# DIN attention kernel: four-slot rings and longer loop body, layer-2 split choice, in-place PSUM tanh, products read from PSUM, the fourth mix batch on GpSimd, retuned lags

A Trainium2 kernel in raw Bass, reviewed for correctness before it was run.

## The reference

~~~python
import numpy as np
import jax
import jax.numpy as jnp
def _softmax(x, axis=-1):
    return jax.nn.softmax(x, axis=axis)
def _gelu(x):
    return jax.nn.gelu(x, approximate=True)
def _silu(x):
    return jax.nn.silu(x)
def _sigmoid(x):
    return jax.nn.sigmoid(x)
def _layernorm(x, axis=-1, eps=1e-05):
    m = jnp.mean(x, axis=axis, keepdims=True)
    v = jnp.var(x, axis=axis, keepdims=True)
    return (x - m) / jnp.sqrt(v + eps)
def _scatter_add(tgt, idx, src, axis=0):
    return tgt.at[idx].add(src)
def _segment_sum(src, seg, n):
    return jax.ops.segment_sum(src, seg, n)
kernel_name = 'mk_rec_standalone_d1_rec_r8_ede5ce'
def setup_inputs(seed: int=0):
    np.random.seed(seed)
    _w = jnp.asarray
    def _rec_inputs():
        import jax
        import jax.numpy as jnp
        _rk = jax.random.key(seed)
        r_mask = jax.random.randint(jax.random.fold_in(_rk, 1), (512, 200), 0, 2, jnp.int32)
        return r_mask
    r_mask = _rec_inputs()
    def _L0_rec_setup():
        import jax, jax.numpy as jnp
        import numpy as np
        B, S, D = (512, 200, 64)
        POS_DIM = 2
        H1, H2 = (80, 40)
        NEG_INF = -1000000000.0
        key = jax.random.key(seed)
        ks = jax.random.split(key, 12)
        scale = lambda fan_in: 1.0 / np.sqrt(fan_in)
        return {'sequence_emb': jax.random.normal(ks[0], (B, S, D), dtype=jnp.float32), 'target_emb': jax.random.normal(ks[1], (B, D), dtype=jnp.float32), 'mask': jax.random.randint(ks[2], (B, S), 0, 2, dtype=jnp.int32), 'pos_emb': jax.random.normal(ks[3], (S, POS_DIM), dtype=jnp.float32) * 0.02, 'proj_w': jax.random.normal(ks[4], (D + POS_DIM, D), dtype=jnp.float32) * scale(D + POS_DIM), 'proj_b': jnp.zeros((D,), dtype=jnp.float32), 'w1': jax.random.normal(ks[5], (4 * D, H1), dtype=jnp.float32) * scale(4 * D), 'b1': jnp.zeros((H1,), dtype=jnp.float32), 'w2': jax.random.normal(ks[6], (H1, H2), dtype=jnp.float32) * scale(H1), 'b2': jnp.zeros((H2,), dtype=jnp.float32), 'w3': jax.random.normal(ks[7], (H2, 1), dtype=jnp.float32) * scale(H2), 'b3': jnp.zeros((1,), dtype=jnp.float32)}
    _L0_rec_all = _L0_rec_setup()
    _L0_rec_in = {k: v for k, v in _L0_rec_all.items() if k in ('sequence_emb', 'target_emb', 'pos_emb', 'proj_w', 'proj_b', 'w1', 'b1', 'w2', 'b2', 'w3', 'b3')}
    del _L0_rec_all
    return {'r_mask': r_mask, 'L0_rec_sequence_emb': _L0_rec_in['sequence_emb'], 'L0_rec_target_emb': _L0_rec_in['target_emb'], 'L0_rec_pos_emb': _L0_rec_in['pos_emb'], 'L0_rec_proj_w': _L0_rec_in['proj_w'], 'L0_rec_proj_b': _L0_rec_in['proj_b'], 'L0_rec_w1': _L0_rec_in['w1'], 'L0_rec_b1': _L0_rec_in['b1'], 'L0_rec_w2': _L0_rec_in['w2'], 'L0_rec_b2': _L0_rec_in['b2'], 'L0_rec_w3': _L0_rec_in['w3'], 'L0_rec_b3': _L0_rec_in['b3']}
def reference(r_mask, L0_rec_sequence_emb, L0_rec_target_emb, L0_rec_pos_emb, L0_rec_proj_w, L0_rec_proj_b, L0_rec_w1, L0_rec_b1, L0_rec_w2, L0_rec_b2, L0_rec_w3, L0_rec_b3):
    import jax
    import jax.numpy as jnp
    def _L0_rec_ref(sequence_emb, target_emb, mask, pos_emb, proj_w, proj_b, w1, b1, w2, b2, w3, b3):
        import jax, jax.numpy as jnp
        import numpy as np
        B, S, D = (512, 200, 64)
        POS_DIM = 2
        H1, H2 = (80, 40)
        NEG_INF = -1000000000.0
        tgt = jnp.broadcast_to(target_emb[:, None, :], (B, S, D))
        pos = jnp.broadcast_to(pos_emb[None, :, :], (B, S, POS_DIM))
        tgt = jnp.concatenate([tgt, pos], axis=-1) @ proj_w + proj_b
        din = jnp.concatenate([tgt, sequence_emb, tgt - sequence_emb, tgt * sequence_emb], axis=-1)
        h = jax.nn.sigmoid(din @ w1 + b1)
        h = jax.nn.sigmoid(h @ w2 + b2)
        score = (h @ w3 + b3)[..., 0]
        score = jnp.where(mask == 0, jnp.float32(NEG_INF), score)
        attn = jax.nn.softmax(score, axis=-1)
        return jnp.einsum('bs,bsd->bd', attn, sequence_emb)
    y = _L0_rec_ref(L0_rec_sequence_emb, L0_rec_target_emb, r_mask, L0_rec_pos_emb, L0_rec_proj_w, L0_rec_proj_b, L0_rec_w1, L0_rec_b1, L0_rec_w2, L0_rec_b2, L0_rec_w3, L0_rec_b3)
    return y
_drawn_inputs = setup_inputs
def setup_inputs(seed=0):
    import zlib
    import numpy as np
    out = dict(_drawn_inputs(seed))
    spreads = {'L0_rec_proj_b': (0.0, 2.0), 'L0_rec_b1': (0.0, 2.0), 'L0_rec_b2': (0.0, 2.0)}
    factors = {'L0_rec_pos_emb': 64.0}
    for name, (base, spread) in spreads.items():
        noise = np.random.default_rng([zlib.crc32(name.encode()), seed]).standard_normal(out[name].shape)
        drawn = base * np.exp(spread * noise) if base else spread * noise
        out[name] = jnp.asarray(drawn.astype(out[name].dtype))
    for name, factor in factors.items():
        out[name] = (out[name] * factor).astype(out[name].dtype)
    return out
~~~

## The kernel before

This version passed the check below.

~~~python
import concourse.bass as bass
from concourse import mybir
from contextlib import ExitStack
def din_attention_program(nc, r_mask, seq, target, pos_emb, proj_w, proj_b, w1, b1, w2, b2, w3, b3, out):
    fp32 = mybir.dt.float32
    fp32r = mybir.dt.float32r
    i32 = mybir.dt.int32
    ALU = mybir.AluOpType
    ACT = mybir.ActivationFunctionType
    AX = mybir.AxisListType
    B, S, D = seq.shape
    H1, H2 = w2.shape
    POS = pos_emb.shape[1]
    P = 128
    Q = B // P
    BLK = 12
    TRI = 3
    K2 = BLK // TRI
    NBLK = -(-S // BLK)
    LASTN = S - (NBLK - 1) * BLK
    NTRI = -(-S // TRI)
    SPAD = NBLK * BLK
    NEG_INF = -1000000000.0
    LOWEST = -3.0e38
    BODY = 3 * BLK
    LOOP0 = 32
    TURNS = (S - LOOP0) // BODY
    LOOP1 = LOOP0 + TURNS * BODY
    END = S + 34
    SEQ_LAG, PROD_LAG, L1_LAG, ADD_LAG, HID_LAG, LO_LAG, L2_LAG, H2_LAG, L3_LAG = 1, 2, 4, 5, 6, 7, 9, 10, 12
    ROWS_LAG, TR_LAG, SOFT_LAG, EXP_LAG = 24, 25, 26, 28
    MIX_LAG = (28, 29, 30)
    VMIX_LAG = 29
    SUM_LAG = (31, 33, 35, 37)
    LAST_SUM_LAG = (30, 31, 32, 30)
    SPLIT = (1, 2)
    NSPLIT = len(SPLIT)
    WMUL_LAG, WADD_LAG = -4, -3
    NCLEAR = 4
    FIRST = 4
    LATE_SLOT = 6
    MASK_SLOT = 14
    NX, NZ, NH, NG = 6, 3, 6, 2
    RING = 3
    seq_v = seq.rearrange("(p q) s d -> p q s d", q=Q)
    mask_v = r_mask.rearrange("(p q) s -> p q s", q=Q)
    tgt_v = target.rearrange("(p q) d -> p q d", q=Q)
    out_v = out.rearrange("(p q) d -> p q d", q=Q)
    ctx = ExitStack()
    with ctx:
        ctx.enter_context(nc.allow_non_contiguous_dma(reason="a few small vectors and the transposed position table"))
        def sb(name, shape, dt=fp32):
            return ctx.enter_context(nc.sbuf_tensor(name, shape, dt))
        def ps(name):
            return ctx.enter_context(nc.psum_tensor(name, [P, 512], fp32))
        def sem(name):
            return ctx.enter_context(nc.semaphore(name))
        seq_sb = [sb(f"seq_sb{r}", [P, Q, BLK, D]) for r in range(RING)]
        mask_i = sb("mask_i", [P, Q, S], i32)
        tgt_sb = sb("tgt_sb", [P, Q, D])
        pos_t = sb("pos_t", [POS, S])
        proj_t2 = sb("proj_t2", [D, 2, D])
        proj_p2 = sb("proj_p2", [POS, 2, D])
        proj_b2 = sb("proj_b2", [P, 1])
        w1_sb = sb("w1_sb", [P, 4, H1])
        w1a, w1b, w1c, w1d = (w1_sb[:, n, :] for n in range(4))
        b1_sb = sb("b1_sb", [H1, 1])
        w2_raw = sb("w2_raw", [H1, H2])
        b2_3 = sb("b2_3", [TRI * H2, 1])
        w3_raw = sb("w3_raw", [H2, 1])
        b3_sb = sb("b3_sb", [BLK, 1])
        ident = sb("ident", [P, P])
        ones = sb("ones", [P, BLK])
        w_add = sb("w_add", [P, 2, H1])
        w_tgt = sb("w_tgt", [P, H1])
        tgt_t = sb("tgt_t", [D, 512])
        T2 = sb("T2", [P, 512])
        P_t = sb("P_t", [D, S])
        w_mul = sb("w_mul", [P, SPAD])
        U = sb("U", [H1, 512])
        V = sb("V", [P, SPAD])
        w2h = sb("w2h", [H1, TRI, H2])
        w2s = sb("w2s", [P, TRI, TRI * H2])
        w2p = sb("w2p", [P, TRI, 2, TRI * H2], fp32r)
        w3s = sb("w3s", [P, K2, BLK])
        w3p = sb("w3p", [P, K2, 2, BLK], fp32r)
        w3h = sb("w3h", [H2, 1])
        bias2 = sb("bias2", [TRI * H2, 1])
        bias3 = sb("bias3", [2 * BLK, 1])
        keep = sb("keep", [P, Q, S])
        sunk = sb("sunk", [P, Q, S])
        W = [sb(f"W{r}", [P, BLK, H1]) for r in range(RING)]
        Vb = [sb(f"Vb{r}", [P, BLK]) for r in range(RING)]
        X = [sb(f"X{r}", [P, 512]) for r in range(NX)]
        Z = [sb(f"Z{r}", [H1, 512]) for r in range(NZ)]
        Hid = [sb(f"Hid{r}", [P, 512]) for r in range(NH)]
        Hhi = {r: sb(f"Hhi{r}", [P, 512], fp32r) for r in range(NH) if r % TRI in SPLIT}
        Hlo = {r: sb(f"Hlo{r}", [P, 512], fp32r) for r in range(NH) if r % TRI in SPLIT}
        G = [sb(f"G{r}", [P, 512]) for r in range(NG)]
        Ghi = [sb(f"Ghi{r}", [P, 512], fp32r) for r in range(NG)]
        Glo = [sb(f"Glo{r}", [P, 512], fp32r) for r in range(NG)]
        rows = sb("rows", [P, 512])
        masked = sb("masked", [P, Q, BLK + 1])
        shifted = sb("shifted", [P, Q, BLK + 1])
        new_max = sb("new_max", [P, Q, 1])
        E = sb("E", [P, Q, BLK + 1])
        mix = sb("mix", [P, Q, BLK + 1, D + 1])
        acc = sb("acc", [P, Q, D + 1])
        inv = sb("inv", [P, Q, 1])
        result = sb("result", [P, Q, D])
        pT = [ps(f"pT{i}") for i in range(2)]
        pL1 = [ps(f"pL1{i}") for i in range(2)]
        pL2 = [ps(f"pL2{i}") for i in range(2)]
        pL3 = ps("pL3")
        pSc = ps("pSc")
        s_seq = [sem(f"seq_loaded{r}") for r in range(RING)]
        s_seq0 = sem("first_steps_loaded")
        s_tgt = sem("target_loaded")
        s_proj = sem("projection_loaded")
        s_w1 = sem("w1_loaded")
        s_small = sem("first_biases_loaded")
        s_w2 = sem("w2_loaded")
        s_late = sem("w3_and_biases_loaded")
        s_mask = sem("mask_loaded")
        s_keep = sem("mask_factors")
        s_zero = sem("w3_cleared")
        s_clear = sem("hidden_cleared")
        s_set = sem("gpsimd_setup")
        s_pset = sem("tensor_setup")
        s_vset = sem("vector_setup")
        s_aset = sem("scalar_setup")
        s_tr = sem("pair_transposed")
        s_copy = sem("seq_copied")
        s_prod = sem("product_written")
        s_wp = sem("split_step")
        s_w = sem("weights_built")
        s_wstep = sem("weights_step")
        s_l1 = sem("layer1_done")
        s_add = sem("targets_added")
        s_hid = sem("hidden1_done")
        s_lo = sem("hidden1_split")
        s_l2 = sem("layer2_done")
        s_g = sem("hidden2_done")
        s_glo = sem("hidden2_split")
        s_l3 = sem("layer3_done")
        s_rows = sem("rows_copied")
        s_sc = sem("scores_transposed")
        s_read = sem("scores_read")
        s_soft = sem("softmax_step")
        s_exp = sem("exp_done")
        s_mix = sem("mix_done")
        s_vmix = sem("mix_done_by_vector")
        s_sum = sem("block_summed")
        s_fin = sem("final_step")
        s_out = sem("output_stored")
        SOFT = 5
        WSTEP = 2
        MIX = len(MIX_LAG)
        VMIX = 2 + Q - MIX
        FROM_1 = {"scalar": (s_hid, s_exp), "tensor": (s_l1, s_sc), "gpsimd": (s_mix,), "vector": (s_read, s_sum, s_vmix)}
        def start_from_1(eng, name):
            for s in FROM_1[name]:
                eng.sem_inc(s, 1)
        def base(s):
            return 1 if any(s is x for group in FROM_1.values() for x in group) else 0
        def wait(eng, s, first, t, per_turn):
            if isinstance(t, int):
                if first > 0:
                    eng.wait_ge(s, base(s) + first)
            else:
                eng.wait_ge(s, t * per_turn + (base(s) + first))
        def run(eng, slot, first=0):
            for tau in range(first, LOOP0):
                slot(tau, 0)
            with eng.Fori(0, TURNS) as t:
                for tau in range(LOOP0, LOOP0 + BODY):
                    slot(tau, t)
            for tau in range(LOOP1, END):
                slot(tau, 0)
        def block_at(tau, lag):
            c, r = divmod(tau - lag, BLK)
            return c if r == 0 and 0 <= c < NBLK else None
        def block_to_sum(tau, q):
            c, last = block_at(tau, SUM_LAG[q]), block_at(tau, LAST_SUM_LAG[q])
            if last is not None and last >= NBLK - 2:
                return last
            return c if c is not None and c < NBLK - 2 else None
        def pool_batches(c):
            return Q // 2 if c == NBLK - 1 else MIX
        def steps_of(c):
            return LASTN if c == NBLK - 1 else BLK
        N_PROJ, N_W1, N_SMALL, N_LATE = 3, 2, 3, 2 * TRI + 2
        block = ctx.enter_context(nc.Block())
        @block.sync
        def _(sp):
            sp.dma_start(tgt_sb[:, :, :], tgt_v).then_inc(s_tgt, 16)
            sp.dma_start(proj_t2[:, :, :], proj_w[0:D, :].unsqueeze(1).to_broadcast([D, 2, D])).then_inc(s_proj, 16)
            sp.dma_start(w1_sb[0:D, :, :], w1.rearrange("(n d) h -> d n h", d=D)).then_inc(s_w1, 16)
            for h in range(2):
                sp.dma_start(proj_b2[h * D:(h + 1) * D, :], proj_b.rearrange("(d a) -> d a", a=1))\
                  .then_inc(s_small, 16)
            sp.dma_start(b1_sb[:, :], b1.rearrange("(h a) -> h a", a=1)).then_inc(s_small, 16)
            sp.dma_start(w2_raw[:, :], w2).then_inc(s_w2, 16)
            sp.dma_start(w3_raw[:, :], w3).then_inc(s_late, 16)
            sp.dma_start(seq_sb[0][:, :, FIRST:BLK, :], seq_v[:, :, FIRST:BLK, :]).then_inc(s_seq[0], 16)
            sp.wait_ge(s_zero, 1)
            for g in range(TRI):
                sp.dma_start(w3s[g * H2:(g + 1) * H2, :, :].rearrange("h k c -> h (k c)")[:, g::BLK + TRI],
                             w3.to_broadcast([H2, K2])).then_inc(s_late, 16)
            for g in range(TRI):
                sp.dma_start(b2_3[g * H2:(g + 1) * H2, :], b2.rearrange("(h a) -> h a", a=1)).then_inc(s_late, 16)
            sp.dma_start(b3_sb[:, :], b3.rearrange("(a b) -> a b", a=1).to_broadcast([BLK, 1])).then_inc(s_late, 16)
            sp.dma_start(mask_i[:, :, :], mask_v).then_inc(s_mask, 16)
            for c in range(1, RING):
                sp.dma_start(seq_sb[c][:, :, :, :], seq_v[:, :, c * BLK:(c + 1) * BLK, :]).then_inc(s_seq[c], 16)
            for c in range(RING, NBLK):
                wait(sp, s_mix, MIX * (c - RING + 1), 0, 0)
                wait(sp, s_vmix, VMIX * (c - RING + 1), 0, 0)
                n = steps_of(c)
                sp.dma_start(seq_sb[c % RING][:, :, 0:n, :], seq_v[:, :, c * BLK:c * BLK + n, :])\
                  .then_inc(s_seq[c % RING], 16)
            sp.wait_ge(s_fin, 2)
            sp.dma_start(out_v, result[:, :, :]).then_inc(s_out, 16)
            sp.wait_ge(s_out, 16)
        @block.scalar
        def _(act):
            start_from_1(act, "scalar")
            act.dma_start(proj_p2[:, :, :], proj_w[D:D + POS, :].unsqueeze(1).to_broadcast([POS, 2, D]))\
               .then_inc(s_proj, 16)
            act.dma_start(pos_t[:, :], pos_emb.rearrange("s j -> j s")).then_inc(s_proj, 16)
            act.dma_start(w1_sb[D:2 * D, :, :], w1.rearrange("(n d) h -> d n h", d=D)).then_inc(s_w1, 16)
            act.dma_start(seq_sb[0][:, :, 0:FIRST, :], seq_v[:, :, 0:FIRST, :]).then_inc(s_seq0, 16)
            act.wait_ge(s_clear, 1)
            for part in list(Hhi.values())[:len(Hhi) // 2]:
                nc.scalar.activation(part[:, :], Hid[0][:, :], ACT.Copy)
            act.wait_ge(s_pset, 3)
            act.wait_ge(s_small, 16 * N_SMALL)
            nc.scalar.activation(T2[:, :], pL1[1][:, :], ACT.Identity, bias=proj_b2[:, 0:1]).then_inc(s_aset, 1)
            def slot(tau, t):
                g = tau - SEQ_LAG
                if 0 <= g < S:
                    h = g % 2 * D
                    if g % 2 == 0:
                        wait(act, s_tr, g // 2 + 1, t, BODY // 2)
                    wait(act, s_l1, g - NX + 1, t, BODY)
                    nc.scalar.activation(X[g % NX][h:h + D, :], pT[g // 2 % 2][h:h + D, :], ACT.Copy)\
                      .then_inc(s_copy, 1)
                g = tau - HID_LAG
                if 0 <= g < S:
                    wait(act, s_add, g + 1, t, BODY)
                    wait(act, s_l2, g - NH + 1, t, BODY)
                    for part in (Hid, Hhi) if g % TRI in SPLIT else (Hid,):
                        last = nc.scalar.activation(part[g % NH][0:H1, :], Z[g % NZ][:, :], ACT.Tanh, scale=0.5)
                    last.then_inc(s_hid, 1)
                g = tau - H2_LAG
                if 0 <= g < S and (g % TRI == TRI - 1 or g == S - 1):
                    k = g // TRI
                    wait(act, s_l2, g + 1, t, BODY)
                    wait(act, s_l3, k - NG + 1, t, BODY // TRI)
                    for part in (G, Ghi):
                        nc.scalar.activation(part[k % NG][0:TRI * H2, :], pL2[k % 2][0:TRI * H2, :], ACT.Tanh,
                                             scale=0.5, bias=bias2[:, 0:1]).then_inc(s_g, 1)
                c = block_at(tau, ROWS_LAG)
                if c is not None:
                    wait(act, s_l3, min(K2 * (c + 1), NTRI), t, BODY // TRI)
                    wait(act, s_sc, c, t, BODY // BLK)
                    nc.scalar.activation(rows[0:2 * BLK, :], pL3[0:2 * BLK, :], ACT.Identity, bias=bias3[:, 0:1])\
                      .then_inc(s_rows, 1)
                c = block_at(tau, EXP_LAG)
                if c is not None:
                    wait(act, s_soft, SOFT * c + 4, t, SOFT * BODY // BLK)
                    wait(act, s_mix, MIX * c, t, MIX * BODY // BLK)
                    wait(act, s_vmix, VMIX * c, t, VMIX * BODY // BLK)
                    n = steps_of(c) + 1
                    nc.scalar.activation(E[:, :, 0:n], shifted[:, :, 0:n], ACT.Exp).then_inc(s_exp, 1)
            for tau in range(L1_LAG):
                slot(tau, 0)
            for part in list(Hhi.values())[len(Hhi) // 2:]:
                nc.scalar.activation(part[:, :], Hid[0][:, :], ACT.Copy)
            for tau in range(L1_LAG, HID_LAG):
                slot(tau, 0)
            act.wait_ge(s_clear, 2)
            act.wait_ge(s_set, 3)
            for tau in range(HID_LAG, H2_LAG):
                slot(tau, 0)
            act.wait_ge(s_vset, 8)
            run(act, slot, H2_LAG)
        @block.tensor
        def _(pe):
            start_from_1(pe, "tensor")
            pe.wait_ge(s_tgt, 16)
            pe.wait_ge(s_set, 2)
            for q in range(Q):
                last = nc.tensor.transpose(pL1[0][0:D, q * P:(q + 1) * P], tgt_sb[:, q, :], ident[:, :])
            last.then_inc(s_pset, 1)
            pe.wait_ge(s_proj, 16 * N_PROJ)
            nc.tensor.matmul(pL2[0][:, 0:S], proj_p2[:, :, :].rearrange("k a m -> k (a m)"), pos_t[:, :],
                             start=True, stop=True).then_inc(s_pset, 1)
            pe.wait_ge(s_vset, 2)
            nc.tensor.matmul(pL1[1][:, :], proj_t2[:, :, :].rearrange("k a m -> k (a m)"), tgt_t[:, :],
                             start=True, stop=True).then_inc(s_pset, 1)
            pe.wait_ge(s_vset, 3)
            nc.tensor.matmul(pL2[1][0:H1, 0:S], w_tgt[0:D, :], P_t[:, :], start=True, stop=True).then_inc(s_pset, 1)
            def slot(tau, t):
                if tau == LATE_SLOT + 1:
                    pe.wait_ge(s_vset, 7)
                    nc.tensor.matmul(pL3[0:TRI * H2, 0:1], w2h[:, :, :].rearrange("k a m -> k (a m)"), ones[0:H1, 0:1],
                                     start=True, stop=True).then_inc(s_pset, 1)
                    nc.tensor.matmul(pSc[0:BLK, 0:1], ones[0:H2, :], w3h[:, :], start=True, stop=True)\
                      .then_inc(s_pset, 1)
                if tau % 2 == 0 and tau < S:
                    p, c, i = tau // 2, tau // BLK, tau % BLK
                    if tau == 0:
                        pe.wait_ge(s_seq0, 16)
                    if i == (FIRST if c == 0 and isinstance(t, int) else 0):
                        wait(pe, s_seq[c % RING], 16 * (c // RING + 1), t, 16)
                    wait(pe, s_copy, 2 * (p - 2) + 2, t, BODY)
                    for q in range(Q):
                        last = nc.tensor.transpose(
                            pT[p % 2][:, q * P:(q + 1) * P],
                            seq_sb[c % RING][:, q, i:i + 2, :].rearrange("p s d -> p (s d)"), ident[:, :])
                    last.then_inc(s_tr, 1)
                g = tau - L2_LAG
                if 0 <= g < S:
                    k, j = divmod(g, TRI)
                    if j in SPLIT:
                        wait(pe, s_lo, k * NSPLIT + SPLIT.index(j) + 1, t, NSPLIT * BODY // TRI)
                    else:
                        wait(pe, s_hid, g + 1, t, BODY)
                    if j == 0:
                        wait(pe, s_g, 2 * (k - 1), t, 2 * BODY // TRI)
                    r = g % NH
                    parts = [(w2s[:, j, :], Hid[r])] if j not in SPLIT else \
                        [(w2p[:, j, 0, :], Hhi[r]), (w2p[:, j, 1, :], Hhi[r]), (w2p[:, j, 0, :], Hlo[r])]
                    for n, (w, hid) in enumerate(parts):
                        last = nc.tensor.matmul(pL2[k % 2][0:TRI * H2, :], w, hid[:, :],
                                                start=(j == 0 and n == 0),
                                                stop=((j == TRI - 1 or g == S - 1) and n == len(parts) - 1))
                    last.then_inc(s_l2, 1)
                g = tau - L1_LAG
                if 0 <= g < S:
                    if g % BLK == 0:
                        wait(pe, s_w, g // BLK + 1, t, BODY // BLK)
                    wait(pe, s_prod, g + 1, t, BODY)
                    wait(pe, s_add, g - 1, t, BODY)
                    nc.tensor.matmul(pL1[g % 2][0:H1, :], W[g // BLK % RING][:, g % BLK, :], X[g % NX][:, :],
                                     start=True, stop=True).then_inc(s_l1, 1)
                g = tau - L3_LAG
                if 0 <= g < S and (g % TRI == TRI - 1 or g == S - 1):
                    k = g // TRI
                    j = k % K2
                    wait(pe, s_glo, k + 1, t, BODY // TRI)
                    if j == 0:
                        wait(pe, s_rows, k // K2, t, BODY // BLK)
                    w = w3p[:, j, :, :].rearrange("k a m -> k (a m)")
                    nc.tensor.matmul(pL3[0:2 * BLK, :], w, Ghi[k % NG][:, :], start=(j == 0), stop=False)
                    nc.tensor.matmul(pL3[0:2 * BLK, :], w, Glo[k % NG][:, :], start=False,
                                     stop=(j == K2 - 1 or g == S - 1)).then_inc(s_l3, 1)
                c = block_at(tau, TR_LAG)
                if c is not None:
                    wait(pe, s_rows, c + 1, t, BODY // BLK)
                    wait(pe, s_read, c, t, BODY // BLK)
                    for q in range(Q):
                        last = nc.tensor.transpose(pSc[:, q * P:(q + 1) * P], rows[:, q * P:(q + 1) * P], ident[:, :])
                    last.then_inc(s_sc, 1)
            for tau in range(4):
                slot(tau, 0)
            pe.wait_ge(s_aset, 1)
            pe.wait_ge(s_vset, 4)
            nc.tensor.matmul(pL2[0][0:H1, :], w_tgt[0:D, :], T2[0:D, :], start=True, stop=True).then_inc(s_pset, 1)
            run(pe, slot, 4)
        @block.gpsimd
        def _(pool):
            start_from_1(pool, "gpsimd")
            nc.gpsimd.memset(ident[:, :], 0.0).then_inc(s_set, 1)
            nc.gpsimd.memset(ones[:, :], 1.0)
            pool.wait_ge(s_set, 1)
            nc.gpsimd.affine_select(out=ident[:, :], in_=ident[:, :], compare_op=ALU.not_equal, fill=1.0, base=0,
                                    pattern=[[-1, P]], channel_multiplier=1).then_inc(s_set, 1)
            nc.gpsimd.memset(acc[:, :, :], 0.0)
            nc.gpsimd.memset(rows[:, :], 0.0)
            for part in Hid[NCLEAR:] + G:
                nc.gpsimd.memset(part[:, :], 0.0)
            for part in Ghi:
                last = nc.gpsimd.memset(part[:, :].bitcast(fp32), 0.0)
            last.then_inc(s_set, 1)
            def weights_mul(c, t):
                r = c % RING
                s0 = c * BLK if isinstance(t, int) else t * BODY + c * BLK
                if c == 0:
                    pool.wait_ge(s_vset, 4)
                wait(pool, s_l1, BLK * (c - RING + 1), t, BODY)
                nc.gpsimd.tensor_tensor(W[r][:, :, :], w_mul[:, bass.ds(s0, BLK)].unsqueeze(2).to_broadcast([P, BLK, H1]),
                                        w1d[:, :].unsqueeze(1).to_broadcast([P, BLK, H1]), ALU.mult)\
                  .then_inc(s_wstep, 1)
                if c == 0:
                    pool.wait_ge(s_vset, 5)
                wait(pool, s_add, BLK * (c - RING + 1), t, BODY)
                nc.gpsimd.tensor_copy(Vb[r][:, :], V[:, bass.ds(s0, BLK)]).then_inc(s_wstep, 1)
            def weights_add(c, t):
                wait(pool, s_wstep, WSTEP * (c + 1), t, WSTEP * BODY // BLK)
                pairs = W[c % RING][:, :, :].rearrange("p (s e) h -> p s e h", e=2)
                nc.gpsimd.tensor_tensor(pairs, pairs, w_add[:, :, :].unsqueeze(1).to_broadcast([P, BLK // 2, 2, H1]),
                                        ALU.add).then_inc(s_w, 1)
            for c in range(2):
                weights_mul(c, 0)
                weights_add(c, 0)
            def slot(tau, t):
                g = tau - LO_LAG
                if 0 <= g < S and g % TRI in SPLIT:
                    wait(pool, s_hid, g + 1, t, BODY)
                    wait(pool, s_l2, g - NH + 1, t, BODY)
                    nc.gpsimd.tensor_tensor(Hlo[g % NH][:, :], Hid[g % NH][:, :], Hhi[g % NH][:, :].bitcast(fp32),
                                            ALU.subtract).then_inc(s_lo, 1)
                c = block_at(tau, WMUL_LAG)
                if c is not None and c >= 2:
                    weights_mul(c, t)
                c = block_at(tau, WADD_LAG)
                if c is not None and c >= 2:
                    weights_add(c, t)
                for q in range(MIX):
                    c = block_at(tau, MIX_LAG[q])
                    if c is not None and q < pool_batches(c):
                        n = steps_of(c)
                        wait(pool, s_exp, c + 1, t, BODY // BLK)
                        wait(pool, s_sum, Q * c, t, Q * BODY // BLK)
                        nc.gpsimd.tensor_tensor(mix[:, q, 1:n + 1, 0:D], seq_sb[c % RING][:, q, 0:n, :],
                                                E[:, q, 1:n + 1].unsqueeze(2).to_broadcast([P, n, D]), ALU.mult)\
                          .then_inc(s_mix, 1)
            run(pool, slot)
        @block.vector
        def _(dve):
            start_from_1(dve, "vector")
            nc.vector.memset(w3s[:, :, :], 0.0).then_inc(s_zero, 1)
            nc.vector.memset(Hid[0][:, :], 0.0).then_inc(s_clear, 1)
            nc.vector.memset(w_add[:, :, :], 0.0)
            nc.vector.memset(w_mul[:, :], 1.0)
            nc.vector.memset(V[:, :], 0.0)
            nc.vector.memset(bias3[:, :], 0.0)
            nc.vector.memset(masked[:, :, 0:1], LOWEST)
            nc.vector.memset(w2s[:, :, :], 0.0).then_inc(s_vset, 1)
            for hid in Hid[1:NCLEAR]:
                last = nc.vector.memset(hid[:, :], 0.0)
            last.then_inc(s_clear, 1)
            dve.wait_ge(s_pset, 1)
            nc.vector.tensor_copy(tgt_t[:, :], pL1[0][0:D, :]).then_inc(s_vset, 1)
            dve.wait_ge(s_pset, 2)
            nc.vector.tensor_copy(P_t[:, :], pL2[0][0:D, 0:S])
            dve.wait_ge(s_w1, 16 * N_W1)
            nc.vector.tensor_tensor(w_tgt[:, :], w1a, w1c, ALU.add).then_inc(s_vset, 1)
            dve.wait_ge(s_vset, 1)
            for h in range(2):
                half = slice(h * D, (h + 1) * D)
                nc.vector.tensor_tensor(w_add[half, h, :], w1b[half, :], w1c[half, :], ALU.subtract)
                last = nc.vector.tensor_copy(w_mul[half, h:S:2], pL2[0][half, h:S:2])
            last.then_inc(s_vset, 1)
            dve.wait_ge(s_pset, 4)
            dve.wait_ge(s_small, 16 * N_SMALL)
            nc.vector.tensor_scalar(V[0:H1, 0:S], pL2[1][0:H1, 0:S], b1_sb[:, 0:1], None, ALU.add)\
              .then_inc(s_vset, 1)
            dve.wait_ge(s_w2, 16)
            nc.vector.tensor_scalar(w2h[:, :, :], w2_raw[:, :].unsqueeze(1).to_broadcast([H1, TRI, H2]), 0.5, None,
                                    ALU.mult)
            for g in range(TRI):
                last = nc.vector.tensor_scalar(w2s[0:H1, g, g * H2:(g + 1) * H2], w2_raw[:, :], 0.5, None, ALU.mult)
            last.then_inc(s_wp, 1)
            dve.wait_ge(s_wp, 1)
            nc.vector.tensor_copy(w2p[:, :, 0, :], w2s[:, :, :]).then_inc(s_wp, 1)
            dve.wait_ge(s_wp, 2)
            nc.vector.tensor_tensor(w2p[:, :, 1, :], w2s[:, :, :], w2p[:, :, 0, :].bitcast(fp32), ALU.subtract)
            def later_layers():
                dve.wait_ge(s_late, 16 * N_LATE)
                nc.vector.tensor_scalar(w3h[:, :], w3_raw[:, :], 0.5, None, ALU.mult)
                nc.vector.tensor_scalar(w3p[:, :, 0, :], w3s[:, :, :], 0.5, None, ALU.mult).then_inc(s_wp, 1)
                dve.wait_ge(s_wp, 3)
                nc.vector.scalar_tensor_tensor(out=w3p[:, :, 1, :], in0=w3s[:, :, :], scalar=0.5,
                                               in1=w3p[:, :, 0, :].bitcast(fp32), op0=ALU.mult, op1=ALU.subtract)\
                  .then_inc(s_vset, 1)
            def later_biases():
                dve.wait_ge(s_pset, 7)
                nc.vector.tensor_scalar(bias2[:, :], pL3[0:TRI * H2, 0:1], b2_3[:, 0:1], 0.5, ALU.add, ALU.mult)
                nc.vector.tensor_tensor(bias3[0:BLK, :], pSc[0:BLK, 0:1], b3_sb[:, :], ALU.add).then_inc(s_vset, 1)
            def mask_factors():
                dve.wait_ge(s_mask, 16)
                nc.vector.tensor_scalar(keep[:, :, :], mask_i[:, :, :], 0.0, None, ALU.not_equal).then_inc(s_keep, 1)
                dve.wait_ge(s_keep, 1)
                nc.vector.tensor_scalar(sunk[:, :, :], keep[:, :, :], 1.0, -NEG_INF, ALU.subtract, ALU.mult)\
                  .then_inc(s_keep, 1)
            def add_parts(c, t):
                n = steps_of(c)
                wait(dve, s_sc, c + 1, t, BODY // BLK)
                nc.vector.tensor_reduce(masked[:, :, 1:n + 1], pSc[:, :].rearrange("p (q s) -> p q s", q=Q)
                                        [:, :, 0:2 * BLK].rearrange("p q (a s) -> p q s a", a=2)[:, :, 0:n, :],
                                        AX.X, ALU.add).then_inc(s_read, 1)
            def mask_scores(c, t):
                n = steps_of(c)
                s0 = c * BLK if isinstance(t, int) else t * BODY + c * BLK
                wait(dve, s_read, c + 1, t, BODY // BLK)
                nc.vector.tensor_tensor(masked[:, :, 1:n + 1], masked[:, :, 1:n + 1], keep[:, :, bass.ds(s0, n)],
                                        ALU.mult).then_inc(s_soft, 1)
            def sink_masked(c, t):
                n = steps_of(c)
                s0 = c * BLK if isinstance(t, int) else t * BODY + c * BLK
                wait(dve, s_soft, SOFT * c + 1, t, SOFT * BODY // BLK)
                nc.vector.tensor_tensor(masked[:, :, 1:n + 1], masked[:, :, 1:n + 1], sunk[:, :, bass.ds(s0, n)],
                                        ALU.add).then_inc(s_soft, 1)
            def find_max(c, t):
                wait(dve, s_soft, SOFT * c + 2, t, SOFT * BODY // BLK)
                nc.vector.tensor_reduce(new_max[:, :, :], masked[:, :, 0:steps_of(c) + 1], AX.X, ALU.max)\
                  .then_inc(s_soft, 1)
            def take_max_off(c, t):
                wait(dve, s_soft, SOFT * c + 3, t, SOFT * BODY // BLK)
                wait(dve, s_exp, c, t, BODY // BLK)
                n = steps_of(c) + 1
                nc.vector.tensor_tensor(shifted[:, :, 0:n], masked[:, :, 0:n],
                                        new_max[:, :, :].to_broadcast([P, Q, n]), ALU.subtract).then_inc(s_soft, 1)
            def carry_max(c, t):
                wait(dve, s_soft, SOFT * c + 4, t, SOFT * BODY // BLK)
                nc.vector.tensor_copy(masked[:, :, 0:1], new_max[:, :, :]).then_inc(s_soft, 1)
            def small_step(step, tau, lag, t):
                c = block_at(tau, lag)
                if c is not None:
                    step(c, t)
            def slot(tau, t):
                if tau == ADD_LAG - 1:
                    dve.wait_ge(s_pset, 5)
                    nc.vector.tensor_copy(U[:, :], pL2[0][0:H1, :]).then_inc(s_vset, 1)
                    dve.wait_ge(s_vset, 6)
                if tau == LATE_SLOT:
                    later_layers()
                if tau == LATE_SLOT + 2:
                    later_biases()
                if tau == MASK_SLOT:
                    mask_factors()
                small_step(find_max, tau, SOFT_LAG + 1, t)
                g = tau - PROD_LAG
                if 0 <= g < S:
                    h = g % 2 * D
                    wait(dve, s_copy, g + 1, t, BODY)
                    nc.vector.tensor_tensor(X[g % NX][D - h:P - h, :], X[g % NX][h:h + D, :], T2[h:h + D, :],
                                            ALU.mult).then_inc(s_prod, 1)
                small_step(add_parts, tau, SOFT_LAG, t)
                small_step(take_max_off, tau, SOFT_LAG + 1, t)
                g = tau - ADD_LAG
                if 0 <= g < S:
                    wait(dve, s_l1, g + 1, t, BODY)
                    wait(dve, s_hid, g - NZ + 1, t, BODY)
                    if g % BLK == 0:
                        wait(dve, s_w, g // BLK + 1, t, BODY // BLK)
                    nc.vector.scalar_tensor_tensor(out=Z[g % NZ][:, :], in0=pL1[g % 2][0:H1, :],
                                                   scalar=Vb[g // BLK % RING][0:H1, g % BLK:g % BLK + 1],
                                                   in1=U[:, :], op0=ALU.add, op1=ALU.add).then_inc(s_add, 1)
                small_step(mask_scores, tau, SOFT_LAG, t)
                small_step(carry_max, tau, SOFT_LAG + 1, t)
                g = tau - H2_LAG - 1
                if 0 <= g < S and (g % TRI == TRI - 1 or g == S - 1):
                    k = g // TRI
                    wait(dve, s_g, 2 * k + 2, t, 2 * BODY // TRI)
                    wait(dve, s_l3, k - NG + 1, t, BODY // TRI)
                    nc.vector.tensor_tensor(Glo[k % NG][:, :], G[k % NG][:, :], Ghi[k % NG][:, :].bitcast(fp32),
                                            ALU.subtract).then_inc(s_glo, 1)
                small_step(sink_masked, tau, SOFT_LAG, t)
                c = block_at(tau, VMIX_LAG)
                if c is not None:
                    n = steps_of(c)
                    wait(dve, s_exp, c + 1, t, BODY // BLK)
                    wait(dve, s_sum, Q * c, t, Q * BODY // BLK)
                    nc.vector.tensor_tensor(mix[:, :, 0, :], acc[:, :, :], E[:, :, 0:1].to_broadcast([P, Q, D + 1]),
                                            ALU.mult).then_inc(s_vmix, 1)
                    nc.vector.tensor_copy(mix[:, :, 1:n + 1, D], E[:, :, 1:n + 1]).then_inc(s_vmix, 1)
                    for q in range(pool_batches(c), Q):
                        nc.vector.tensor_tensor(mix[:, q, 1:n + 1, 0:D], seq_sb[c % RING][:, q, 0:n, :],
                                                E[:, q, 1:n + 1].unsqueeze(2).to_broadcast([P, n, D]), ALU.mult)\
                          .then_inc(s_vmix, 1)
                for q in range(Q):
                    c = block_to_sum(tau, q)
                    if c is not None:
                        n = steps_of(c) + 1
                        wait(dve, s_vmix, VMIX * (c + 1) + MIX - pool_batches(c), t, VMIX * BODY // BLK)
                        if q < pool_batches(c):
                            wait(dve, s_mix, MIX * c + q + 1, t, MIX * BODY // BLK)
                        nc.vector.tensor_reduce(acc[:, q, :], mix[:, q, 0:n, :].rearrange("p s d -> p d s"), AX.X,
                                                ALU.add).then_inc(s_sum, 1)
            dve.wait_ge(s_aset, 1)
            run(dve, slot)
            wait(dve, s_sum, Q * NBLK, 0, 0)
            nc.vector.reciprocal(inv[:, :, :], acc[:, :, D:D + 1]).then_inc(s_fin, 1)
            dve.wait_ge(s_fin, 1)
            nc.vector.tensor_tensor(result[:, :, :], acc[:, :, 0:D], inv[:, :, :].to_broadcast([P, Q, D]), ALU.mult)\
              .then_inc(s_fin, 1)
_INS = ['r_mask', 'L0_rec_sequence_emb', 'L0_rec_target_emb', 'L0_rec_pos_emb', 'L0_rec_proj_w', 'L0_rec_proj_b',
        'L0_rec_w1', 'L0_rec_b1', 'L0_rec_w2', 'L0_rec_b2', 'L0_rec_w3', 'L0_rec_b3']
def kernel(**inputs):
    import numpy as _np
    import concourse.bacc as _bacc
    from concourse import mybir as _mybir
    from concourse.bass_utils import run_bass_kernel_spmd as _run
    nc = _bacc.Bacc("TRN2", target_bir_lowering=False, num_devices=1)
    arrays, args = {}, []
    for name in _INS:
        a = _np.ascontiguousarray(inputs[name])
        arrays[f"in_{name}"] = a
        args.append(nc.dram_tensor(f"in_{name}", a.shape, _mybir.dt.from_np(a.dtype), kind="ExternalInput").ap())
    b, _, d = inputs['L0_rec_sequence_emb'].shape
    out = nc.dram_tensor("out_dram", (b, d), _mybir.dt.float32, kind="ExternalOutput").ap()
    din_attention_program(nc, *args, out)
    r = _run(nc, [arrays], core_ids=[0])
    return r.results[0]["out_dram"]
~~~

## The change

The change aims to shorten the steady-state pipeline. The sequence and weight rings grow to four blocks, with a loop body of four blocks, and ten of every twelve layer-2 steps use the cheaper split fp32r matmuls. The full-precision layer-2 activation is written back into its PSUM bank, which removes the `G` buffers. VectorE forms the target product straight from the transposed PSUM tile, GpSimd takes the fourth mix batch, and lags and waits are retuned to match.

~~~diff
--- before.py
+++ after.py
@@ -21,28 +21,28 @@
     NTRI = -(-S // TRI)
     SPAD = NBLK * BLK
     NEG_INF = -1000000000.0
     LOWEST = -3.0e38
-    BODY = 3 * BLK
+    BODY = 4 * BLK
     LOOP0 = 32
     TURNS = (S - LOOP0) // BODY
     LOOP1 = LOOP0 + TURNS * BODY
-    END = S + 34
-    SEQ_LAG, PROD_LAG, L1_LAG, ADD_LAG, HID_LAG, LO_LAG, L2_LAG, H2_LAG, L3_LAG = 1, 2, 4, 5, 6, 7, 9, 10, 12
-    ROWS_LAG, TR_LAG, SOFT_LAG, EXP_LAG = 24, 25, 26, 28
-    MIX_LAG = (28, 29, 30)
-    VMIX_LAG = 29
-    SUM_LAG = (31, 33, 35, 37)
-    LAST_SUM_LAG = (30, 31, 32, 30)
-    SPLIT = (1, 2)
-    NSPLIT = len(SPLIT)
-    WMUL_LAG, WADD_LAG = -4, -3
+    END = S + 37
+    SEQ_LAG, PROD_LAG, L1_LAG, ADD_LAG, HID_LAG, LO_LAG, L2_LAG, H2_LAG, L3_LAG = 1, 2, 4, 5, 6, 7, 10, 11, 13
+    ROWS_LAG, TR_LAG, SOFT_LAG, EXP_LAG = 25, 26, 27, 29
+    MIX_LAG = (29, 31, 33, 35)
+    VMIX_LAG = 30
+    SUM_LAG = (32, 34, 36, 38)
+    LAST_SUM_LAG = (31, 32, 33, 34)
+    WHOLE = (0, 6)
+    SPLITS = BLK - len(WHOLE)
+    WMUL_LAG, WADD_LAG = -10, -7
     NCLEAR = 4
-    FIRST = 4
+    FIRST = 6
     LATE_SLOT = 6
     MASK_SLOT = 14
     NX, NZ, NH, NG = 6, 3, 6, 2
-    RING = 3
+    RING = 4
     seq_v = seq.rearrange("(p q) s d -> p q s d", q=Q)
     mask_v = r_mask.rearrange("(p q) s -> p q s", q=Q)
     tgt_v = target.rearrange("(p q) d -> p q d", q=Q)
     out_v = out.rearrange("(p q) d -> p q d", q=Q)
@@ -93,11 +93,10 @@
         Vb = [sb(f"Vb{r}", [P, BLK]) for r in range(RING)]
         X = [sb(f"X{r}", [P, 512]) for r in range(NX)]
         Z = [sb(f"Z{r}", [H1, 512]) for r in range(NZ)]
         Hid = [sb(f"Hid{r}", [P, 512]) for r in range(NH)]
-        Hhi = {r: sb(f"Hhi{r}", [P, 512], fp32r) for r in range(NH) if r % TRI in SPLIT}
-        Hlo = {r: sb(f"Hlo{r}", [P, 512], fp32r) for r in range(NH) if r % TRI in SPLIT}
-        G = [sb(f"G{r}", [P, 512]) for r in range(NG)]
+        Hhi = [sb(f"Hhi{r}", [P, 512], fp32r) for r in range(NH)]
+        Hlo = [sb(f"Hlo{r}", [P, 512], fp32r) for r in range(NH)]
         Ghi = [sb(f"Ghi{r}", [P, 512], fp32r) for r in range(NG)]
         Glo = [sb(f"Glo{r}", [P, 512], fp32r) for r in range(NG)]
         rows = sb("rows", [P, 512])
         masked = sb("masked", [P, Q, BLK + 1])
@@ -179,8 +178,12 @@
                 slot(tau, 0)
         def block_at(tau, lag):
             c, r = divmod(tau - lag, BLK)
             return c if r == 0 and 0 <= c < NBLK else None
+        def is_split(g):
+            return g % BLK not in WHOLE and g < S - 2
+        def splits_before(g):
+            return sum(is_split(i) for i in range(g))
         def block_to_sum(tau, q):
             c, last = block_at(tau, SUM_LAG[q]), block_at(tau, LAST_SUM_LAG[q])
             if last is not None and last >= NBLK - 2:
                 return last
@@ -230,9 +233,9 @@
             act.dma_start(pos_t[:, :], pos_emb.rearrange("s j -> j s")).then_inc(s_proj, 16)
             act.dma_start(w1_sb[D:2 * D, :, :], w1.rearrange("(n d) h -> d n h", d=D)).then_inc(s_w1, 16)
             act.dma_start(seq_sb[0][:, :, 0:FIRST, :], seq_v[:, :, 0:FIRST, :]).then_inc(s_seq0, 16)
             act.wait_ge(s_clear, 1)
-            for part in list(Hhi.values())[:len(Hhi) // 2]:
+            for part in Hhi[:NH // 2]:
                 nc.scalar.activation(part[:, :], Hid[0][:, :], ACT.Copy)
             act.wait_ge(s_pset, 3)
             act.wait_ge(s_small, 16 * N_SMALL)
             nc.scalar.activation(T2[:, :], pL1[1][:, :], ACT.Identity, bias=proj_b2[:, 0:1]).then_inc(s_aset, 1)
@@ -248,19 +251,20 @@
                 g = tau - HID_LAG
                 if 0 <= g < S:
                     wait(act, s_add, g + 1, t, BODY)
                     wait(act, s_l2, g - NH + 1, t, BODY)
-                    for part in (Hid, Hhi) if g % TRI in SPLIT else (Hid,):
+                    for part in (Hid, Hhi) if is_split(g) else (Hid,):
                         last = nc.scalar.activation(part[g % NH][0:H1, :], Z[g % NZ][:, :], ACT.Tanh, scale=0.5)
                     last.then_inc(s_hid, 1)
                 g = tau - H2_LAG
                 if 0 <= g < S and (g % TRI == TRI - 1 or g == S - 1):
                     k = g // TRI
                     wait(act, s_l2, g + 1, t, BODY)
                     wait(act, s_l3, k - NG + 1, t, BODY // TRI)
-                    for part in (G, Ghi):
-                        nc.scalar.activation(part[k % NG][0:TRI * H2, :], pL2[k % 2][0:TRI * H2, :], ACT.Tanh,
-                                             scale=0.5, bias=bias2[:, 0:1]).then_inc(s_g, 1)
+                    for part in (Ghi[k % NG], pL2[k % 2]):
+                        last = nc.scalar.activation(part[0:TRI * H2, :], pL2[k % 2][0:TRI * H2, :], ACT.Tanh,
+                                                    scale=0.5, bias=bias2[:, 0:1])
+                    last.then_inc(s_g, 1)
                 c = block_at(tau, ROWS_LAG)
                 if c is not None:
                     wait(act, s_l3, min(K2 * (c + 1), NTRI), t, BODY // TRI)
                     wait(act, s_sc, c, t, BODY // BLK)
@@ -274,9 +278,9 @@
                     n = steps_of(c) + 1
                     nc.scalar.activation(E[:, :, 0:n], shifted[:, :, 0:n], ACT.Exp).then_inc(s_exp, 1)
             for tau in range(L1_LAG):
                 slot(tau, 0)
-            for part in list(Hhi.values())[len(Hhi) // 2:]:
+            for part in Hhi[NH // 2:]:
                 nc.scalar.activation(part[:, :], Hid[0][:, :], ACT.Copy)
             for tau in range(L1_LAG, HID_LAG):
                 slot(tau, 0)
             act.wait_ge(s_clear, 2)
@@ -313,25 +317,25 @@
                     if tau == 0:
                         pe.wait_ge(s_seq0, 16)
                     if i == (FIRST if c == 0 and isinstance(t, int) else 0):
                         wait(pe, s_seq[c % RING], 16 * (c // RING + 1), t, 16)
-                    wait(pe, s_copy, 2 * (p - 2) + 2, t, BODY)
+                    wait(pe, s_prod, 2 * (p - 2) + 2, t, BODY)
                     for q in range(Q):
                         last = nc.tensor.transpose(
                             pT[p % 2][:, q * P:(q + 1) * P],
                             seq_sb[c % RING][:, q, i:i + 2, :].rearrange("p s d -> p (s d)"), ident[:, :])
                     last.then_inc(s_tr, 1)
                 g = tau - L2_LAG
                 if 0 <= g < S:
                     k, j = divmod(g, TRI)
-                    if j in SPLIT:
-                        wait(pe, s_lo, k * NSPLIT + SPLIT.index(j) + 1, t, NSPLIT * BODY // TRI)
+                    if is_split(g):
+                        wait(pe, s_lo, splits_before(g) + 1, t, SPLITS * BODY // BLK)
                     else:
                         wait(pe, s_hid, g + 1, t, BODY)
                     if j == 0:
-                        wait(pe, s_g, 2 * (k - 1), t, 2 * BODY // TRI)
+                        wait(pe, s_glo, k - 1, t, BODY // TRI)
                     r = g % NH
-                    parts = [(w2s[:, j, :], Hid[r])] if j not in SPLIT else \
+                    parts = [(w2s[:, j, :], Hid[r])] if not is_split(g) else \
                         [(w2p[:, j, 0, :], Hhi[r]), (w2p[:, j, 1, :], Hhi[r]), (w2p[:, j, 0, :], Hlo[r])]
                     for n, (w, hid) in enumerate(parts):
                         last = nc.tensor.matmul(pL2[k % 2][0:TRI * H2, :], w, hid[:, :],
                                                 start=(j == 0 and n == 0),
@@ -378,11 +382,11 @@
             nc.gpsimd.affine_select(out=ident[:, :], in_=ident[:, :], compare_op=ALU.not_equal, fill=1.0, base=0,
                                     pattern=[[-1, P]], channel_multiplier=1).then_inc(s_set, 1)
             nc.gpsimd.memset(acc[:, :, :], 0.0)
             nc.gpsimd.memset(rows[:, :], 0.0)
-            for part in Hid[NCLEAR:] + G:
+            for part in Hid[NCLEAR:]:
                 nc.gpsimd.memset(part[:, :], 0.0)
-            for part in Ghi:
+            for part in Ghi + Glo:
                 last = nc.gpsimd.memset(part[:, :].bitcast(fp32), 0.0)
             last.then_inc(s_set, 1)
             def weights_mul(c, t):
                 r = c % RING
@@ -406,9 +410,9 @@
                 weights_mul(c, 0)
                 weights_add(c, 0)
             def slot(tau, t):
                 g = tau - LO_LAG
-                if 0 <= g < S and g % TRI in SPLIT:
+                if 0 <= g < S and is_split(g):
                     wait(pool, s_hid, g + 1, t, BODY)
                     wait(pool, s_l2, g - NH + 1, t, BODY)
                     nc.gpsimd.tensor_tensor(Hlo[g % NH][:, :], Hid[g % NH][:, :], Hhi[g % NH][:, :].bitcast(fp32),
                                             ALU.subtract).then_inc(s_lo, 1)
@@ -536,9 +540,9 @@
                 g = tau - PROD_LAG
                 if 0 <= g < S:
                     h = g % 2 * D
                     wait(dve, s_copy, g + 1, t, BODY)
-                    nc.vector.tensor_tensor(X[g % NX][D - h:P - h, :], X[g % NX][h:h + D, :], T2[h:h + D, :],
+                    nc.vector.tensor_tensor(X[g % NX][D - h:P - h, :], pT[g // 2 % 2][h:h + D, :], T2[h:h + D, :],
                                             ALU.mult).then_inc(s_prod, 1)
                 small_step(add_parts, tau, SOFT_LAG, t)
                 small_step(take_max_off, tau, SOFT_LAG + 1, t)
                 g = tau - ADD_LAG
@@ -554,12 +558,12 @@
                 small_step(carry_max, tau, SOFT_LAG + 1, t)
                 g = tau - H2_LAG - 1
                 if 0 <= g < S and (g % TRI == TRI - 1 or g == S - 1):
                     k = g // TRI
-                    wait(dve, s_g, 2 * k + 2, t, 2 * BODY // TRI)
+                    wait(dve, s_g, k + 1, t, BODY // TRI)
                     wait(dve, s_l3, k - NG + 1, t, BODY // TRI)
-                    nc.vector.tensor_tensor(Glo[k % NG][:, :], G[k % NG][:, :], Ghi[k % NG][:, :].bitcast(fp32),
-                                            ALU.subtract).then_inc(s_glo, 1)
+                    nc.vector.tensor_tensor(Glo[k % NG][0:TRI * H2, :], pL2[k % 2][0:TRI * H2, :],
+                                            Ghi[k % NG][0:TRI * H2, :].bitcast(fp32), ALU.subtract).then_inc(s_glo, 1)
                 small_step(sink_masked, tau, SOFT_LAG, t)
                 c = block_at(tau, VMIX_LAG)
                 if c is not None:
                     n = steps_of(c)
~~~

## The check

The check is the build for the chip, then a run in the instruction-level simulator with its race detector on. The run must end, and the outputs must be finite and agree with the reference within bounds. The ways it can end:

A. it passes
B. a data race: two accesses to the same memory (SBUF, PSUM or DRAM) that nothing orders, a PSUM bank conflict among them
C. a semaphore race: a wait that different increments can meet, or an increment or clear that is not ordered with a wait and can change what the wait sees
D. deadlock or hang: instructions wait on each other for ever, whether the build finds the cycle, the simulator stops, or the run times out
E. NaN or inf turns up in an output or on the way
F. wrong values: finite, but they differ from the reference by more than the check allows
G. a read of memory that was never written or still holds another tile's data, or an access out of bounds
H. the build refuses the kernel: no space, an operand or instruction that the hardware rules do not allow, or a check of the builder such as low-precision accumulation
I. the chip stops the program with an error

## The review, before the run

**Loop arithmetic.** `BODY`=48, `TURNS`=168//48=3 and `LOOP1`=176. A turn of 48 is a multiple of every ring: four blocks for `seq_sb`/`W`/`Vb`, 6 for X and Hid, 3 for Z. It also holds 24 pairs for `pT` and 16 triples for `pL2`, Ghi and Glo. Static indices inside `Fori` therefore stay right. Each `s_seq[r]` gains 16 per turn. At c=16 PE waits for 16*(4+1)=80, and slot 0 is loaded for c=0,4,8,12,16.

**Split counts.** `SPLITS`=10, so `s_lo` rises by 40 per turn, matching `SPLITS * BODY // BLK`. No in-loop g exceeds 169, so `g < S - 2` matters only after the loop. Steps 198 and 199 go whole on all engines that ask `is_split`. All six Hhi tiles are copied from the zeroed `Hid[0]` before act writes `Hid[0]` at tau 6, so rows 80–127 are defined.

**pT.** PE now waits `s_prod >= 2*(p-2)+2`. Every product waited `s_copy >= g+1`, so act's read and DVE's read both precede the rewrite. The last needed product is at DVE tau 2p-1 and the transpose is at PE tau 2p. At start-up, PE tau 4 needs the g=1 product at DVE tau 3, which precedes DVE's `s_pset` 5 wait at tau 4. No cycle.

**pT, two readers.** Act may copy partitions 64–127 for odd g while DVE reads partitions 0–63 of the same bank for even g. The Trainium skill's PSUM page puts collisions at bank × 32-partition quadrant, and these halves share no quadrant. Reads of the same half are ordered by `s_copy`.

**pL2 in place.** Act writes Ghi from `pL2`, then overwrites `pL2` with tanh; only the second activation increments `s_g`. ACT is strict FIFO, so that increment covers both. The first read and second write have only program order between them, a same-engine write-after-read. The VectorE page's stale-data warning concerns read-after-write, so it does not settle this order. DVE waits `s_g >= k+1`. PE reopens the bank with `start=True` only after `s_glo >= k-1`, meaning k-2 has been subtracted. DVE's subtract has one PSUM input, and all PSUM writes are fp32.

**Glo rows.** DVE now writes only rows 0–119. GpSimd zeroes all of Glo first, and `s_set` 3 reaches DVE through act and `s_g`. L3 reads 128 defined rows.

**Mix counts.** `MIX`=4 and `VMIX`=2. Block 16 has two pool batches, so DVE adds two `s_vmix` increments: 32+4=36, equal to the wait 2*17+4-2. Blocks 0–14 sum at lags 32/34/36/38, after pool's 29/31/33/35. The previous block's last sum is at 12c+26, ahead of mix at 12c+29 and vmix at 12c+30. Block 15's q=3 sum at DVE tau 214 waits on pool tau 215. That pool step needs only `s_exp` and `s_sum >= 60`, so it does not wait back. For block 0, q2 and q3 fall inside the loop; their zero `s_sum` target becomes 1 through `base`.

**Weights.** Mul at 12c-10 and add at 12c-7 precede use at 12c+4. Reuse waits `s_l1`/`s_add` >= 12(c-3), which closes block c-4. `w_mul` slices end at 204=SPAD.

**Sequence reuse.** A reload waits for all four mixes of block c-4, at pool tau 12c-13, before PE uses it at 12c. `FIRST`=6 is even, so the pair at tau 6 waits for the second DMA.

**Lags.** L2 at g+10 follows the split at g+7. H2 is at 3k+13, Glo at 3k+14, L3 at 3k+15, and the `pL2` reuse for k+2 at 3k+16. Rows at 12c+25 follow the last L3 at 12c+24. `END`=237 exceeds the last sum, tau 226.

**Space and numerics.** About 176 kB per partition of SBUF and all eight PSUM banks. The split keeps hi·hi, lo·hi and hi·lo, as before.

Least trust: the unsemaphored act read then act write of `pL2`, followed by the shared `pT` bank; both depend on how strict the detector is.

A 77%, B 13%, C 1%, D 3%, E 1%, F 2%, G 1%, H 2%, I 0%.

Forecast: A

## The result

The version passed the check.

## An earlier try

An earlier version of this change failed with a data race:

~~~text
PsumBankConflict: PSUM bank conflict (core 0): DVE READ(pT0) and the earlier Activation READ(pT0) both use PSUM bank 0, partitions 0-31, and nothing orders them: the earlier instruction is Activation instruction #9 and engine DVE is only synchronized with Activation instructions through #8. Two engines may not access one 2048-byte PSUM bank within the same 32-partition quadrant at the same time, reads included and whether or not their bytes overlap (here partitions 0-63 on Activation and 0-63 on DVE): the bank is one single-ported RAM per partition and the hardware does not arbitrate. On trn2 the NEFF runs to completion and NRT reports TRAINIUM_NC_ERROR_TYPE_PSUM_COLLISION (NRT_EXEC_COMPLETED_WITH_ERR, code 1004), a colliding read can return corrupted data and a colliding Activation or DVE write is mostly dropped; measured for every pairing of a PE write, an Activation read or write and a DVE read or write in one block, clean across quadrants and across banks. Order the two with a semaphore wait, or put them on different banks. (neuron-cc's scheduler fences such pairs, in a pass concourse does not run; Tile serializes the accesses to each PSUM bank.)
[cut]
~~~

From that version to this one:

~~~diff
--- before.py
+++ after.py
@@ -318,7 +318,6 @@
                         pe.wait_ge(s_seq0, 16)
                     if i == (FIRST if c == 0 and isinstance(t, int) else 0):
                         wait(pe, s_seq[c % RING], 16 * (c // RING + 1), t, 16)
-                    wait(pe, s_copy, 2 * (p - 2) + 2, t, BODY)
                     wait(pe, s_prod, 2 * (p - 2) + 2, t, BODY)
                     for q in range(Q):
                         last = nc.tensor.transpose(
@@ -346,7 +345,6 @@
                 if 0 <= g < S:
                     if g % BLK == 0:
                         wait(pe, s_w, g // BLK + 1, t, BODY // BLK)
-                    wait(pe, s_copy, g + 1, t, BODY)
                     wait(pe, s_prod, g + 1, t, BODY)
                     wait(pe, s_add, g - 1, t, BODY)
                     nc.tensor.matmul(pL1[g % 2][0:H1, :], W[g // BLK % RING][:, g % BLK, :], X[g % NX][:, :],
@@ -542,8 +540,7 @@
                 g = tau - PROD_LAG
                 if 0 <= g < S:
                     h = g % 2 * D
-                    wait(dve, s_tr, g // 2 + 1, t, BODY // 2)
-                    wait(dve, s_l1, g - NX + 1, t, BODY)
+                    wait(dve, s_copy, g + 1, t, BODY)
                     nc.vector.tensor_tensor(X[g % NX][D - h:P - h, :], pT[g // 2 % 2][h:h + D, :], T2[h:h + D, :],
                                             ALU.mult).then_inc(s_prod, 1)
                 small_step(add_parts, tau, SOFT_LAG, t)
~~~

## Why

**Products read straight from `pT`.** This is the place an earlier run decides. ScalarE copies `pT[g // 2 % 2][h:h + D, :]` into `X`, and VectorE now multiplies the same half of the same bank.

In the failing try the product waited only for `s_tr` and `s_l1`. Both engines could then read partitions 0-63 at once after the transpose. The tool stopped on `DVE READ(pT0)` against `Activation READ(pT0)`, "reads included".

The passing version has `wait(dve, s_copy, g + 1, t, BODY)`. Copy g carries one `s_copy` increment, so the product of step g starts after that copy. That one wait also stands in for the two it replaced:
- Copy g follows ScalarE's own wait on `s_tr`.
- Copy g follows `wait(act, s_l1, g - NX + 1, t, BODY)`, so the `X` slot is free.

ScalarE may still copy step g+1 while VectorE reads step g. If g is even, that is the other half of the bank, hence other quadrants. If g is odd, the next pair is in the other bank.

**PE's shorter waits.** PE reuses a `pT` bank after `wait(pe, s_prod, 2 * (p - 2) + 2, t, BODY)`. A product follows its copy, so `s_prod` covers both readers. In layer 1, `wait(pe, s_prod, g + 1, t, BODY)` covers both halves of `X[g % NX]` in the same way. Waiting for `s_copy` alone at the transpose would leave VectorE's read unordered with the rewrite (not run).

**In-place tanh in `pL2`.**
- ScalarE reads the bank into `Ghi`, then overwrites it. Only the second activation increments `s_g`.
- VectorE waits with `wait(dve, s_g, k + 1, t, BODY // TRI)`.
- PE reopens the bank for triple k after `wait(pe, s_glo, k - 1, t, BODY // TRI)`, which means triple k-2 has been subtracted. PE's layer-3 step for triple k-2, one slot earlier in its program, already waits for the same `s_glo` count, so this order does not rest on the layer-2 wait alone. The old wait could not stay as written: it counted two `s_g` increments per triple, and there is now one.
- For k=0 that wait vanishes. VectorE's set-up read of `pL2[0]` into `U` is `s_vset` 6, and PE waits for `s_vset` 7 before its first layer-2 step.

**Rings against the body.** `BODY` is 48, four blocks, and `RING` is 4, so the static indices hold on every turn. Each `s_seq[r]` gains 16 per turn, as `wait(pe, s_seq[c % RING], 16 * (c // RING + 1), t, 16)` expects. With `RING` left at 3, four blocks per turn would have shifted the slot each turn (not run).

**Split counts.** Residues 0 and 6 are whole, so ten of twelve steps split and `s_lo` gains 40 per turn, equal to `SPLITS * BODY // BLK`. The largest real step any engine handles inside the loop is below 198, so the `g < S - 2` exception acts only in the unrolled tail. Residues 0 and 6 are both j=0, and step 199 is whole with j=1. ScalarE, PE and GpSimd ask the same `is_split`.

**Mix counts.** `VMIX` is 2 and `MIX` is 4. Blocks 0 to 15 give 64 increments of `s_mix` and 32 of `s_vmix`. Block 16 gives two more of `s_mix` and four of `s_vmix`. Its sums wait for work counts 65 and 66 on `s_mix` and 36 on `s_vmix`, before the starting 1.

**Rows of `Glo`.** VectorE writes rows 0 to 119 only. GpSimd zeroes all of `Glo`, and `act.wait_ge(s_set, 3)` carries that order through `s_g` and `s_glo` to PE.

**Not settled.** The earlier tool message is cut at its end, so it does not show whether that version held other faults. No timing is shown, so any gain in speed is open.

## On a chip

The pass leaves open how ScalarE's two back-to-back activations on `pL2` behave, where the second overwrites what the first reads with no semaphore between them. The Trainium skill's VectorE page reports stale data only for a same-engine read after a write, so for this write-after-read nothing shown settles the chip. That ScalarE and VectorE may use different halves of one `pT` bank together rests on the skill's PSUM page, which measured different quadrants as clean.

## The review in hindsight

The forecast was right. The step that decided it was "Reads of the same half are ordered by `s_copy`", set beside the observation that the opposite halves share no quadrant. The earlier try failed exactly where that order was missing, so the review tested the right condition.

The check that "Every product waited `s_copy >= g+1`" also justified PE's single `s_prod` wait. The counts for `s_lo`, `s_vmix` and the rings agree with the code.

The runs do not settle the ranking of risk. The review put "the unsemaphored act read then act write of `pL2`" first and the shared `pT` bank second. The reviewed version raced at neither; the race at `pT` belongs to the earlier try, which lacked the wait on `s_copy`. The review also left the reuse of `X` slots unsaid. It is safe because `s_copy` carries ScalarE's wait on `s_l1`.

## What to carry to other kernels

When an operand moves from an SBUF copy to the PSUM bank it was copied from, the bank gains a second reading engine if another engine made the copy. Reads of one bank and quadrant by two engines need an order just as a write and a read do, and waiting for the producer alone does not give it. Then check that whoever rewrites the bank waits for the last reader, and that one wait really carries the others it replaces.
